# A change to a kernel

A Trainium2 kernel in raw Bass. Each change is traced through the code before it is run; then its result is given, and at the end why.

## The inputs

From the reference program:

~~~python
kernel_name = 'mk_recurrent_d2_jaxref_r8_6437e5'
~~~

The reference program's inputs, by name, type and shape:

~~~text
L0_attn_hidden_states: float32 [4, 1024, 256]
L0_attn_Wq: float32 [256, 256]
L0_attn_bq: float32 [256]
L0_attn_Wk: float32 [128, 256]
L0_attn_bk: float32 [128]
L0_attn_Wv: float32 [128, 256]
L0_attn_bv: float32 [128]
L0_attn_Wo: float32 [256, 256]
L0_attn_bo: float32 [256]
L0_attn_rand_matrix: float32 [8, 16]
L0_ffn_wg: float32 [8, 256]
L0_ffn_w1: float32 [8, 256, 352]
L0_ffn_w2: float32 [8, 176, 256]
L1_attn_Wq: float32 [256, 256]
L1_attn_bq: float32 [256]
L1_attn_Wk: float32 [256, 256]
L1_attn_bk: float32 [256]
L1_attn_Wv: float32 [256, 256]
L1_attn_bv: float32 [256]
L1_attn_Wo: float32 [256, 256]
L1_attn_bo: float32 [256]
L1_ffn_gate_w: float32 [16, 256]
L1_ffn_expert_gate_up: float32 [16, 352, 256]
L1_ffn_expert_down: float32 [16, 256, 176]
L1_ffn_shared_gate_up: float32 [1408, 256]
L1_ffn_shared_down: float32 [256, 704]
L1_ffn_shared_gate_vec: float32 [1, 256]
~~~

## The kernel

This version passes the check below. Parts that the changes do not touch are left out, as marked.

~~~python
from contextlib import ExitStack, contextmanager
import concourse.bass as bass
from concourse import mybir
F32 = mybir.dt.float32
F32R = mybir.dt.float32r
ALU = mybir.AluOpType
ACT = mybir.ActivationFunctionType
AX = mybir.AxisListType
P = 128
BATCH, SEQ, HID = 4, 1024, 256
TOKENS = BATCH * SEQ
TILES = TOKENS // P
KT = HID // P
CHUNK = 512
# ... lines 15 to 74 left out
def new_semaphore(nc, ctx, name):
# ... lines 76 to 78 left out
class Steps:
    def __init__(self, eng, sem):
        self.eng, self.sem, self.n, self.base = eng, sem, 0, 0
    def link(self, ins):
        self.n += 1
        ins.then_inc(self.sem, 1)
        self.eng.wait_ge(self.sem, self.base + self.n)
def three_passes(pe, out, w_hi, w_lo, x_hi, x_lo, kt, first=True, last=True, check=False):
    n = 0
    for k in range(kt):
        for w, x in ((w_hi, x_hi), (w_hi, x_lo), (w_lo, x_hi)):
            ins = pe.matmul(out, w(k), x(k), start=first and n == 0, stop=last and n == 3 * kt - 1,
                            skip_group_check=check)
            n += 1
    return ins
# ... lines 94 to 101 left out
def split_weights(nc, tag, pairs, loads, scale=(), shared=None, blank=None, blanked=None):
    with phase(nc, shared) as (ctx, block):
# ... lines 104 to 116 left out
        def _(dve):
# ... lines 118 to 124 left out
            for n, (raw, hi, lo) in enumerate(pairs):
                dve.wait_ge(hi_done, n + 1)
                dve.tensor_tensor(lo, raw, hi.bitcast(F32), ALU.subtract).then_inc(lo_done, 1)
# ... lines 128 to 163 left out
class Routing:
    def __init__(self, nc, ctx, tag, logits, E, TOP, guard, NT, owned, tile_ids, pos, wts, te):
        T = TILES
        def sb(name, shape, dt=F32):
            return ctx.enter_context(nc.sbuf_tensor(f"{tag}_{name}", shape, dt))
        def sem(name):
            return new_semaphore(nc, ctx, f"{tag}_{name}")
# ... lines 171 to 185 left out
        self.steps, self.shifted, self.soft_done, self.cum_done, self.prefix_done, self.prefix_out, self.rank_done, self.slots_done = (
            sem(x) for x in ("steps", "shifted", "soft_done", "cum_done", "prefix_done", "prefix_out", "rank_done", "slots_done"))
# ... lines 188 to 197 left out
    def pieces(self, dve, bank):
        T, E, TOP = TILES, self.E, self.TOP
# ... lines 200 to 205 left out
        def soften(part):
            if part == 0:
                r.link(dve.tensor_reduce(top[:, :], logits[:, :, 0:E], AX.X, ALU.max))
            if part == 1:
                dve.tensor_tensor(left[:, :, :], logits[:, :, 0:E], over(top[:, :]), ALU.subtract).then_inc(self.shifted, 1)
# ... lines 211 to 244 left out
        def place(part):
# ... lines 246 to 251 left out
            if part == 1:
# ... lines 253 to 256 left out
                r.link(dve.tensor_scalar(whole[:, :], need[:, :], ROUND, ROUND, ALU.add, ALU.subtract))
# ... lines 258 to 269 left out
            if part == 4:
                r.link(dve.tensor_tensor(base[:, :], ends[:, :], need[:, :], ALU.subtract))
                r.link(dve.scalar_tensor_tensor(base[:, :], base[:, :], float(P), self.prefix[:, 0:E], ALU.mult, ALU.add))
            if part == 5:
                r.link(dve.tensor_tensor(cum[:, :, :], cum[:, :, :], used[:, :, :], ALU.subtract))
# ... lines 275 to 293 left out
        def piece(at):
            if at < self.SOFT:
                soften(at)
            elif at < self.SOFT + TOP * self.CHOICE:
                choose(*divmod(at - self.SOFT, self.CHOICE))
            elif at < self.PREFIX - 1:
                add_up(at - self.SOFT - TOP * self.CHOICE)
            elif at < self.PIECES - self.OWNED:
                place(at - (self.PREFIX - 1))
            else:
                owners(at - (self.PIECES - self.OWNED))
# ... lines 305 to 314 left out
def first_attention(nc, a, x_v, x_sb, rows, mean_rstd, xs_dram, logits, w_raw, XT_hi, XT_lo, w_all, bias, cos, sin, rblk, ident,
                    before, every, tile_ids, o_dram, pos, wts, te, sent):
    NQ, NQK, NV = HEADS * D, QK_HEADS * D, KV_HEADS * D
    BATCHED, GROUP, PAIR = 4, 4, 2
    BESIDE, RING = 3 * POS_TILES, RING0
    QUADS, PAIRS = TILES // GROUP, TILES // PAIR
    with phase(nc) as (ctx, block):
        def sem(name):
            return new_semaphore(nc, ctx, f"fa_{name}")
        def sb(name, shape, dt=F32):
            return ctx.enter_context(nc.sbuf_tensor(f"fa_{name}", shape, dt))
        def ps(name, shape, n):
            return [ctx.enter_context(nc.psum_tensor(f"fa_{name}{i}", shape, F32)) for i in range(n)]
# ... lines 328 to 339 left out
        psT, psO = ps("psT", [P, CHUNK], 2), ps("psO", [P, CHUNK], 2)
        psQ, psV, psR, psP = (ps(x, [P, CHUNK], 1)[0] for x in ("psQ", "psV", "psR", "psP"))
        (eps_done, root_done, rstd_done, xn_done, xT_done, hi_done, lo_done, logits_out, whi_done, wlo_done, qk_done, qk_out, v_done,
         v_out, bias_part, rot_parts, rot_done, sq_done, n2_done, norm_done, norm_part, inv_done, rotT_done, rotT_out, p_done, p_out,
         turns_part, turns_done, apart_done, sine_done, sines_done, A_done, centred, weighed_done, sums_done, out_done, ones_done) = (
            sem(x) for x in (
# ... lines 346 to 349 left out
        x_in = [sem(f"x_in{g}") for g in range(QUADS)]
        w_in, ident_in, bias_in, trig_in, rblk_in, sums_in, ids_in = (sem(x) for x in (
            "w_in", "ident_in", "bias_in", "trig_in", "rblk_in", "sums_in", "ids_in"))
        emptied, stored = [sem("emptied0"), sem("emptied1")], [sem("stored0"), sem("stored1")]
# ... lines 354 to 359 left out
        def slots(q):
            return slice(PAIR * q % RING, PAIR * q % RING + PAIR)
# ... lines 362 to 398 left out
        def _(dve):
            route = routing.pieces(dve, psT[0])
# ... lines 401 to 411 left out
            def normalise(q):
                dve.wait_ge(rstd_done, q * PAIR // GROUP + 1)
                for t in range(PAIR * q, PAIR * (q + 1)):
                    dve.tensor_scalar(rows[:, t, :], x_sb[:, t, :], mean_rstd[:, t, 0:1], mean_rstd[:, t, 1:2], ALU.subtract, ALU.mult)\
                       .then_inc(xn_done, 1)
            def low_half(q):
                dve.wait_ge(hi_done, q + 1)
                two = slots(q)
                dve.tensor_tensor(XT_lo[:, two, :], psT[q % 2][:, :].rearrange("p (t n) -> p t n", t=PAIR), XT_hi[:, two, :].bitcast(F32),
                                  ALU.subtract).then_inc(lo_done, 1)
# ... lines 422 to 443 left out
            def whole_turns(t, i, b):
                dve.wait_ge(turns_part, t * 2 + 1)
                dve.tensor_scalar(whole[:, i % 2, :, :], turns[:, i % 2, :, :], ROUND, ROUND, ALU.add, ALU.subtract)\
                   .then_inc(turns_part, 1)
            def fraction(t, i, b):
                dve.wait_ge(turns_part, t * 2 + 2)
                f = turns[:, i % 2, :, :]
                dve.tensor_tensor(f, f, whole[:, i % 2, :, :], ALU.subtract).then_inc(turns_done, 1)
            def differences(t, i, b):
# ... lines 453 to 457 left out
                dve.tensor_tensor(apart[:, i % 2, :, :, :], q4, k4, ALU.subtract).then_inc(apart_done, 1)
# ... lines 459 to 463 left out
            def centre(t, i, b):
                dve.wait_ge(A_done, t + 1)
                dve.tensor_scalar(A[:, i % 2, :, :], A[:, i % 2, :, :], RF / 2.0, None, ALU.subtract).then_inc(centred, 1)
# ... lines 467 to 475 left out
            def beside(n):
# ... lines 477 to 487 left out
                for at in ROUTED.get(n, ()):
                    route(at)
# ... lines 490 to 493 left out
            s.link(dve.tensor_tensor(b_lo[:, :], bias[:, :], b_hi[:, :].bitcast(F32), ALU.subtract))
# ... lines 495 to 497 left out
            dve.tensor_tensor(w_all[1], w_raw[:], w_all[0].bitcast(F32), ALU.subtract).then_inc(wlo_done, 1)
# ... lines 499 to 501 left out
        def _(act):
# ... lines 503 to 506 left out
            def high_half(q):
                act.wait_ge(xT_done, q + 1)
                if PAIR * q >= RING:
                    act.wait_ge(v_done, PAIR * (q + 1) - RING)
                act.activation(XT_hi[:, slots(q), :], psT[q % 2][:, :].rearrange("p (t n) -> p t n", t=PAIR), ACT.Copy)\
                   .then_inc(hi_done, 1)
            def keep_logits(t, i, b):
                if isinstance(t, int) and t < PAIRS:
                    act.wait_ge(v_done, t + 1)
                    act.activation(logits[:, PAIR * t:PAIR * (t + 1), :], psV[:, NV:NV + PAIR * E0].rearrange("p (t e) -> p t e", e=E0),
                                   ACT.Copy).then_inc(logits_out, 1)
            def take_qkv(t, i, b):
# ... lines 519 to 521 left out
                act.activation(qk[:, i % 2, :], psQ[:, 0:NQK], ACT.Copy).then_inc(qk_out, 1)
# ... lines 523 to 525 left out
            def take_v(t, i, b):
                act.wait_ge(v_done, t + 1)
                act.activation(tile_of(v, t), psV[:, 0:NV], ACT.Copy).then_inc(v_out, 1)
            def keep_rotT(t, i, b):
# ... lines 530 to 532 left out
                act.activation(rotT[:, i % 2, :], psR[:, 0:NQK], ACT.Copy).then_inc(rotT_out, 1)
            def keep_p(t, i, b):
# ... lines 535 to 537 left out
                act.activation(p_sb[:, i, :, :].rearrange("p h f -> p (h f)"), psP[:, 0:QK_HEADS * RF], ACT.Copy).then_inc(p_out, 1)
# ... lines 539 to 553 left out
            def take_out(t, i, b):
# ... lines 555 to 557 left out
                act.activation(out[:, i % 2, :], psO[i % 2][:, 0:NQ], ACT.Copy).then_inc(out_done, 1)
# ... lines 559 to 572 left out
            act.activation(w_all[0], w_raw[:], ACT.Copy).then_inc(whi_done, 1)
# ... lines 574 to 604 left out
        def _(pe):
# ... lines 606 to 609 left out
            def transpose(q):
                pe.wait_ge(xn_done, PAIR * (q + 1))
                if q >= 2:
                    pe.wait_ge(lo_done, q - 1)
                for t in range(PAIR * q, PAIR * (q + 1)):
                    for k in range(KT):
                        at = (t - PAIR * q) * HID + k * P
                        ins = pe.transpose(psT[q % 2][:, at:at + P], rows[:, t, k * P:(k + 1) * P], ident[:])
                ins.then_inc(xT_done, 1)
            def project(t, i, b):
# ... lines 620 to 623 left out
                three_passes(pe, psQ[:, 0:NQK], lambda k: x_hi(t, k), lambda k: x_lo(t, k), lambda k: w_all[0][:, k, 0:NQK],
# ... lines 625 to 629 left out
                three_passes(pe, psV[:, 0:NV], lambda k: x_hi(t, k), lambda k: x_lo(t, k), lambda k: w_all[0][:, k, NQK:NQK + NV],
                             lambda k: w_all[1][:, k, NQK:NQK + NV], KT, last=False, check=True)
                ins = pe.matmul(psV[:, 0:NV], ones[:], b_two[:, NQK:NQK + NV], start=False, stop=True, skip_group_check=True)
                if t < PAIRS:
                    for j, s in enumerate(range(PAIR * t, PAIR * (t + 1))):
                        ins = three_passes(pe, psV[:, NV + j * E0:NV + (j + 1) * E0], lambda k: x_hi(s, k), lambda k: x_lo(s, k),
# ... lines 636 to 649 left out
                    ins = pe.matmul(psP[:, k * 64:(k + 1) * 64], rotT[:, i % 2, k * P:(k + 1) * P], rblk[:],
                                    start=k == 0, stop=True, skip_group_check=True)
                ins.then_inc(p_done, 1)
            def sum_groups(t, i, b):
                pe.wait_ge(weighed_done, t + 1)
                if t >= 2:
                    pe.wait_ge(out_done, t - 1)
                for g in range(KV_HEADS):
                    ins = pe.matmul(psO[i % 2][:, 0:NQ], ident[:], weighed[:, i % 2, g, :], start=g == 0, stop=g == KV_HEADS - 1)
                ins.then_inc(sums_done, 1)
            pe.wait_ge(ident_in, 16)
            for n in range(TILES + 12):
                if 0 <= n - 1 < PAIRS:
                    transpose(n - 1)
                if n == PREFIXED:
                    pe.wait_ge(sums_in, 32)
                    pe.wait_ge(lo_done, PAIRS)
                    routing.sum_prefixes(pe, psT[0], before, every)
                if n == 2:
                    pe.wait_ge(wlo_done, 1)
                    pe.wait_ge(bias_part, 4)
                    pe.wait_ge(ones_done, 2)
                    pe.wait_ge(rblk_in, 16)
                for lag, stage in ((2, project), (3, transpose_rotated), (12, sum_groups), (4, random_projection)):
                    if lag <= n < TILES + lag:
                        stage(n - lag, (n - lag) % POS_TILES, (n - lag) // POS_TILES)
class Buffers:
    RAW, SB, XR, YR = 2, 4, 4, 4
    def __init__(self, nc, ctx, tag, arena, OB, OT):
        self.OB = OB
        self.raw, self.wo, self.bo, self.o_st, self.oT, self.s_sb, self.xs, self.ys = spans(
            arena, (self.RAW, WE), (KT, HID), (HID,), (OB, HID), (OT, HID), (self.SB, HID), (self.XR, HID), (self.YR, HID))
        self.wo_in, self.bo_in = new_semaphore(nc, ctx, f"{tag}_wo_in"), new_semaphore(nc, ctx, f"{tag}_bo_in")
        self.raw_in = [new_semaphore(nc, ctx, f"{tag}_raw_in{i}") for i in range(self.RAW)]
        self.staged = [new_semaphore(nc, ctx, f"{tag}_staged{i}") for i in range(OB)]
    def load(self, sp, o_tile, wo_dram, bo_dram, w_dram):
        for t in range(self.OB):
            src = o_tile(t)
            sp.dma_start(self.o_st[:, t, :].rearrange("p (g n) -> p g n", g=src.shape[1]), src).then_inc(self.staged[t], 16)
        sp.dma_start(self.wo, wo_dram).then_inc(self.wo_in, 16)
        for i in range(self.RAW):
            sp.dma_start(self.raw[:, i, :], w_dram[i]).then_inc(self.raw_in[i], 16)
        sp.dma_start(self.bo, bo_dram.partition_broadcast(P)).then_inc(self.bo_in, 16)
class Early(Buffers):
    WB = 3
    def __init__(self, nc, ctx, arena):
        super().__init__(nc, ctx, "early", arena, 4, TILES // E1)
        self.X, = spans(arena, (2, KT, CHUNK))
        self.w_raw, = spans(arena[:, self.RAW * WE:], (MIDS, WT))
        assert 2 * KT * CHUNK <= self.RAW * WE and self.WB * WT <= KT * HID + HID + self.OB * HID + 2 * HID + self.SB * HID
        self.xt_in = [[new_semaphore(nc, ctx, f"early_xt_in{i}_{k}") for k in range(KT)] for i in range(2)]
        self.w_in = [new_semaphore(nc, ctx, f"early_w_in{i}") for i in range(MIDS)]
def project_beside_experts(nc, tag, o_tile, scale, s_keep, s_dram, w_dram, E, NT, te, w_hi, w_lo, xs_dram, ys_dram, ident, bufs,
                           load_first=None, load_last=None, lag=2, rows=None, pos=None, sent=None):
    XR, YR, RAW, OB, SB = bufs.XR, bufs.YR, bufs.RAW, bufs.OB, bufs.SB
    LAG, PAIR, LATER = lag, TILES // E, (lag - 1) // 2
    FIRST = POS_TILES * -(-(E + LAG) // POS_TILES)
    def projected(n):
        return range(PAIR * n, PAIR * (n + 1)) if 0 <= n < E else ()
    with phase(nc) as (ctx, block):
        def sem(name):
            return new_semaphore(nc, ctx, f"{tag}_{name}")
        def sb(name, shape, dt=F32):
            return ctx.enter_context(nc.sbuf_tensor(f"{tag}_{name}", shape, dt))
        def ps(name):
            return [ctx.enter_context(nc.psum_tensor(f"{tag}_{name}{i}", [P, CHUNK], F32)) for i in range(2)]
        x_hi, x_lo = sb("x_hi", [P, 2, HID], F32R), sb("x_lo", [P, 2, HID], F32R)
        h = sb("h", [P, 2, 2 * P])
# ... lines 718 to 724 stand in the diff
            sem(x) for x in ("oT_done", "oT_out", "s_done", "s_out", "hiw_done", "low_done"))
        kept = [sem(f"kept{i}") for i in range(SB)]
        h_blank = sem("h_blank")
        turns_T, turns_Y = [], []
        for n in range(NT + LAG + 4):
            turns_T += [("o", t) for t in projected(n)] + [("x", n - LAG)] * (0 <= n - LAG < NT)
            turns_Y += [("o", t) for t in projected(n - 1)] + [("x", n - LAG - 3)] * (0 <= n - LAG - 3 < NT)
        place_T, place_Y = ({x: k for k, x in enumerate(turns)} for turns in (turns_T, turns_Y))
        assert all(place[k, t] % 2 == t % 2 for place in (place_T, place_Y) for k, t in place if k == "x")
        (xT_done, xhi_done, xlo_done, up_done, silu_done, h_done, hT_done, hhi_done, hlo_done, down_done, y_out) = (
            sem(x) for x in ("xT_done", "xhi_done", "xlo_done", "up_done", "silu_done", "h_done", "hT_done", "hhi_done", "hlo_done",
                             "down_done", "y_out"))
        x_in, stored = [sem(f"x_in{i}") for i in range(XR)], [sem(f"stored{i}") for i in range(YR)]
        @block.sync
        def _(sp):
            def load(t, i, b):
                row = sp.snap(t) if not isinstance(t, int) else t
                if rows is not None and isinstance(t, int) and t == 0:
                    for done in sent:
                        sp.wait_ge(done, 16 * TILES * TOP0 // len(sent))
                if late(t, XR):
                    sp.wait_ge(xT_done, t - (XR - 1))
                sp.dma_start(xs[:, i % XR, :], xs_dram.rearrange("(t p) n -> t p n", p=P)[bass.ds(row, 1)]
                             .rearrange("a p n -> p (a n)")).then_inc(x_in[i % XR], 16)
            def store(t, i, b):
                row = sp.snap(t) if not isinstance(t, int) else t
                sp.wait_ge(y_out, t + 1)
                sp.dma_start(ys_dram.rearrange("(t p) n -> t p n", p=P)[bass.ds(row, 1)].rearrange("a p n -> p (a n)"),
                             ys[:, i % YR, :]).then_inc(stored[i % YR], 16)
            def beside(n):
                if n == FIRST - 1 and load_last is not None:
                    sp.wait_ge(low_done, E)
                    sp.wait_ge(s_out, TILES)
                    for i in range(SB):
                        sp.wait_ge(kept[i], 16 * TILES // SB)
                    load_last(sp)
                w = n - LATER
                if RAW <= w < E:
                    sp.wait_ge(low_done, w - (RAW - 1))
                    sp.dma_start(raw[:, w % RAW, :], w_dram[w]).then_inc(raw_in[w % RAW], 16)
                for t in projected(n):
                    if t < OB:
                        continue
                    sp.wait_ge(oT_done, t - (OB - 1))
                    src = o_tile(t)
                    sp.dma_start(o_st[:, t % OB, :].rearrange("p (g n) -> p g n", g=src.shape[1]), src).then_inc(staged[t % OB], 16)
            if load_first is not None:
                load_first(sp)
            in_steps(sp, (LAG - 2, load), (LAG + XR + 1, store), tiles=NT, first=FIRST, beside=beside)
            for i in range(YR):
                sp.wait_ge(stored[i], 16 * len(range(i, NT, YR)))
        if rows is not None:
            @block.gpsimd
            def _(pool):
                for j in range(LEFT0):
                    pool.wait_ge(oT_done, j * 4 // 3 + 1)
                    send(pool, pos, TOP0, rows, xs_dram, sent, TILES * TOP0 - LEFT0 + j)
        @block.tensor
        def _(pe):
            owners = {}
            def load_owner(t, i, b):
                _, values = nc.values_load_multi_w_load_instructions(te[0:1, t:t + 1], (pe.engine,), min_val=0, max_val=E - 1,
                                                                      skip_runtime_bounds_check_because="a count of ends, cut to E - 1 where it is written")
                owners.clear() if t == 0 else owners.pop(t - 4, None)
                owners[t] = values[0]
            def free(turns, at, x_out, o_out):
                if at >= 2:
                    kind, last = turns[at - 2]
                    pe.wait_ge(x_out if kind == "x" else o_out, last + 1)
# ... lines 794 to 815 stand in the diff
            def up(t, i, b):
                e = owners[t]
                pe.wait_ge(xlo_done, t + 1)
                if t < E:
                    pe.wait_ge(low_done, t + 1)
                if late(t, 2):
                    pe.wait_ge(h_done, t - 1)
                n = 0
                for k in range(KT):
                    for x, w in ((x_hi, w_hi), (x_hi, w_lo), (x_lo, w_hi)):
                        ins = pe.matmul(psU[i % 2][:, 0:WU], x[:, i % 2, k * P:(k + 1) * P],
                                        w[:, bass.ds(e, 1), k * WU:(k + 1) * WU].rearrange("p a n -> p (a n)"),
                                        start=n == 0, stop=n == 3 * KT - 1)
                        n += 1
                ins.then_inc(up_done, 1)
            def transpose_h(t, i, b):
                pe.wait_ge(h_done, t + 1)
                if late(t, 2):
                    pe.wait_ge(hlo_done, t - 1)
                for k in range(2):
                    ins = pe.transpose(psH[i % 2][:, k * P:(k + 1) * P], h[:, i % 2, k * P:(k + 1) * P], ident[:])
                ins.then_inc(hT_done, 1)
            def down(t, i, b):
                e = owners[t]
                pe.wait_ge(hlo_done, t + 1)
                free(turns_Y, place_Y["x", t], y_out, s_out)
                body, rest, start = KT * WU, KT * WU + HID, True
                for x, w, first in ((h_hi[:, i % 2, 0:P], w_hi, body), (h_hi[:, i % 2, 0:P], w_lo, body), (h_lo[:, i % 2, :], w_hi, body),
                                    (h_hi[:, i % 2, P:2 * P], w_hi, rest), (h_hi[:, i % 2, P:2 * P], w_lo, rest)):
                    ins = pe.matmul(psY[i % 2][:, 0:HID], x, w[:, bass.ds(e, 1), first:first + HID].rearrange("p a n -> p (a n)"),
                                    start=start, stop=first == rest and w is w_lo)
                    start = False
                ins.then_inc(down_done, 1)
            for n in range(NT + LAG + 3):
                for j in range(PAIR):
                    for t in projected(n)[j:j + 1]:
                        transpose_o(t)
                    for t in projected(n - 1)[j:j + 1]:
                        project(t)
                for lag, stage in ((LAG, transpose), (LAG + 1, up), (LAG, load_owner), (LAG + 2, transpose_h), (LAG + 3, down)):
                    if lag <= n < NT + lag:
                        stage(n - lag, (n - lag) % POS_TILES, (n - lag) // POS_TILES)
        @block.scalar
        def _(act):
            def x_high(t, i, b):
                act.wait_ge(xT_done, t + 1)
                if late(t, 2):
                    act.wait_ge(up_done, t - 1)
                act.activation(x_hi[:, i % 2, :], psT[i % 2][:, 0:HID], ACT.Copy).then_inc(xhi_done, 1)
            def activate(t, i, b):
                act.wait_ge(up_done, t + 1)
                if late(t, 2):
                    act.wait_ge(hT_done, t - 1)
                act.activation(silu[:, i % 2, :], psU[i % 2][:, 0:MID], ACT.Silu).then_inc(silu_done, 1)
            def h_high(t, i, b):
                act.wait_ge(hT_done, t + 1)
                if late(t, 2):
                    act.wait_ge(down_done, t - 1)
                act.activation(h_hi[:, i % 2, :], psH[i % 2][:, 0:2 * P], ACT.Copy).then_inc(hhi_done, 1)
            def take(t, i, b):
                act.wait_ge(down_done, t + 1)
                if late(t, YR):
                    act.wait_ge(stored[i % YR], (t - i % YR) * 4)
                act.activation(ys[:, i % YR, :], psY[i % 2][:, 0:HID], ACT.Copy).then_inc(y_out, 1)
            def keep(t):
                act.wait_ge(s_out, t + 1)
                act.dma_start(s_dram[t], s_sb[:, t % SB, :]).then_inc(kept[t % SB], 16)
            def beside(n):
                for t in projected(n):
# ... lines 885 to 891 stand in the diff
                    act.activation(w_hi[:, w, :], raw[:, w % RAW, :], ACT.Copy).then_inc(hiw_done, 1)
# ... lines 893 to 898 stand in the diff
                    act.wait_ge(kept[i], 16 * TILES // SB)
        @block.vector
        def _(dve):
            def x_low(t, i, b):
                dve.wait_ge(xhi_done, t + 1)
                if late(t, 2):
                    dve.wait_ge(up_done, t - 1)
                dve.tensor_tensor(x_lo[:, i % 2, :], psT[i % 2][:, 0:HID], x_hi[:, i % 2, :].bitcast(F32), ALU.subtract)\
                   .then_inc(xlo_done, 1)
            def gated(t, i, b):
                dve.wait_ge(silu_done, t + 1)
                def twice(x):
                    return x.unsqueeze(1).broadcast_to([P, 2, REST])
                both = h[:, i % 2, P:2 * P].rearrange("p (c n) -> p c n", c=2)[:, :, 0:REST]
                dve.tensor_tensor(both, twice(silu[:, i % 2, P:MID]), twice(psU[i % 2][:, MID + P:WU]), ALU.mult)
                dve.tensor_tensor(h[:, i % 2, 0:P], silu[:, i % 2, 0:P], psU[i % 2][:, MID:MID + P], ALU.mult).then_inc(h_done, 1)
            def h_low(t, i, b):
                dve.wait_ge(hhi_done, t + 1)
                if late(t, 2):
                    dve.wait_ge(down_done, t - 1)
                dve.tensor_tensor(h_lo[:, i % 2, :], psH[i % 2][:, 0:P], h_hi[:, i % 2, 0:P].bitcast(F32), ALU.subtract)
# ... lines 920 to 927 stand in the diff
                            dve.wait_ge(sent[m % len(sent)], 16 * (m // len(sent) + 1))
                    if s_keep is None and t >= SB:
                        dve.wait_ge(kept[t % SB], t // SB * 16)
                    dst = s_sb[:, t % SB, :] if s_keep is None else s_keep[:, t, :]
                    dve.scalar_tensor_tensor(dst, psY[place_Y["o", t] % 2][:, 0:HID], scale, bo, ALU.mult, ALU.add).then_inc(s_out, 1)
                w = n - LATER
                if 0 <= w < E:
# ... lines 935 to 940 stand in the diff
def gather(pool, y_dram, pos, dst, tile, TOP, got):
    for k in range(TOP):
        pool.indirect_dma_start(dst[:, k, :], None, y_dram, bass.IndirectOffsetOnAxis(pos[:, tile, k:k + 1], 0)).then_inc(got, 16)
def gate_and_project(nc, y_dram, pos, wts, got, x_sb, s_sb, x1_dram, mean_rstd, logits, w_qk, w_vr, bias_qk, bias_v, ident,
                     qk_dram, v_dram, xt_dram, first_slot, first_in, zeroed, shared=None):
    BUFS, RING, KEPT = 4, 3, 8
    R, BASE, QK_LAG = len(got), 8, 5
    assert BUFS == TPC == QK_TILES and R == BUFS
    NV = HID + RW1
    with phase(nc, shared) as (ctx, block):
        def sem(name):
            return new_semaphore(nc, ctx, f"gp_{name}")
        def sb(name, shape, dt=F32):
            return ctx.enter_context(nc.sbuf_tensor(f"gp_{name}", shape, dt))
        def ps(name, shape, n):
            return [ctx.enter_context(nc.psum_tensor(f"gp_{name}{i}", shape, F32)) for i in range(n)]
        y, c = sb("y", [P, R, TOP0, HID]), sb("c", [P, BUFS, HID])
        XT_hi, XT_lo = sb("XT_hi", [P, KT, RING, CHUNK], F32R), sb("XT_lo", [P, KT, RING, CHUNK], F32R)
        XT = sb("XT", [P, KT, RING, CHUNK])
        v_st = sb("v_st", [P, BUFS, HEADS, VW])
        qk_hi, qk_lo = sb("qk_hi", [P, BUFS, CHUNK], F32R), sb("qk_lo", [P, BUFS, CHUNK], F32R)
        psT, psV, psK = ps("psT", [P, HID], 2), ps("psV", [P, CHUNK], 2), ps("psK", [P, CHUNK], BUFS)
        count, aggr_step = tile_statistics(nc, ctx, "ln1", x_sb, mean_rstd)
        (first_done, comb_done, gate_done, mul_done, sum_done, eps_done, root_done, rstd_done, xn_done, xT_done, hi_done, lo_done,
         v_done, v_out, logits_out, pads_done, qk_done, qkhi_out, qklo_out, xT_out) = (
            sem(x) for x in ("first_done", "comb_done", "gate_done", "mul_done", "sum_done", "eps_done", "root_done", "rstd_done",
                             "xn_done", "xT_done", "hi_done", "lo_done", "v_done", "v_out", "logits_out", "pads_done", "qk_done",
                             "qkhi_out", "qklo_out", "xT_out"))
        x1_stored = [sem(f"x1_stored{i}") for i in range(KEPT)]
        saved = [sem(f"saved{i}") for i in range(RING)]
        v_stored = [sem(f"v_stored{i}") for i in range(BUFS)]
        qk_stored = [sem(f"qk_stored{i}") for i in range(BUFS)]
        def steps(*stages):
            for n in range(TILES + max(lag for lag, _ in stages)):
                for lag, stage in stages:
                    if lag <= n < TILES + lag:
                        stage(n - lag)
        def columns(XT, t, k=slice(None)):
            return XT[:, k, t // TPC % RING, t % TPC * P:t % TPC * P + P]
        @block.gpsimd
        def _(pool):
            for b in range(BUFS):
                pool.memset(v_st[:, b, :, D:VW], 1.0).then_inc(pads_done, 1)
            def rows(t):
                if t >= R:
                    pool.wait_ge(comb_done, t - R + 1)
                gather(pool, y_dram, pos, y[:, t % R, :, :], t, TOP0, got[t % R])
            def product(t):
                pool.wait_ge(gate_done, t + 1)
                pool.tensor_tensor(s_sb[:, t, :], s_sb[:, t, :], c[:, t % BUFS, :], ALU.mult).then_inc(mul_done, 1)
            steps((0, rows), (2, product))
        @block.vector
        def _(dve):
            def combine(t):
                dve.wait_ge(first_done, t + 1)
                a = c[:, t % BUFS, :]
                dve.scalar_tensor_tensor(a, y[:, t % R, 1, :], wts[:, t, 1:2], a, ALU.mult, ALU.add).then_inc(comb_done, 1)
            def residual(t):
                dve.wait_ge(mul_done, t + 1)
                dve.tensor_tensor(x_sb[:, t, :], s_sb[:, t, :], x_sb[:, t, :], ALU.add).then_inc(sum_done, 1)
                dve.wait_ge(sum_done, t + 1)
                count(dve, t)
                if t % TPC == TPC - 1:
                    some = mean_rstd[:, t - TPC + 1:t + 1, 1]
                    dve.wait_ge(aggr_step, t + 1)
                    dve.tensor_scalar(some, some, EPS, None, ALU.add).then_inc(eps_done, 1)
            def inverse_root(t):
                if t % TPC == TPC - 1:
                    some = mean_rstd[:, t - TPC + 1:t + 1, 1]
                    dve.wait_ge(root_done, t // TPC + 1)
                    dve.reciprocal(some, some).then_inc(rstd_done, 1)
            def normalise(t):
                dve.wait_ge(rstd_done, t // TPC + 1)
                dve.wait_ge(x1_stored[t % KEPT], 16 * (t // KEPT + 1))
                dve.tensor_scalar(x_sb[:, t, :], x_sb[:, t, :], mean_rstd[:, t, 0:1], mean_rstd[:, t, 1:2], ALU.subtract, ALU.mult)\
                   .then_inc(xn_done, 1)
            def low_half(t):
                dve.wait_ge(hi_done, t + 1)
                dve.tensor_tensor(columns(XT_lo, t), psT[t % 2][:].rearrange("p (k n) -> p k n", k=KT),
                                  columns(XT_hi, t).bitcast(F32), ALU.subtract).then_inc(lo_done, 1)
# ... lines 1021 to 1026 left out
            def qk_low_half(k):
# ... lines 1028 to 1031 left out
                dve.scalar_tensor_tensor(qk_lo[:, m, :], psK[m][:], bias_qk[:, m:m + 1], qk_hi[:, m, :].bitcast(F32),
                                         ALU.add, ALU.subtract).then_inc(qklo_out, 1)
# ... lines 1034 to 1037 left out
        def _(act):
            def first(t):
# ... lines 1040 to 1042 left out
                act.activation(c[:, t % BUFS, :], y[:, t % R, 0, :], ACT.Copy, scale=wts[:, t, 0:1]).then_inc(first_done, 1)
# ... lines 1044 to 1051 left out
            def keep_logits(t):
                act.wait_ge(v_done, t + 1)
                act.wait_ge(v_out, t + 1)
                act.activation(logits[:, t, :], psV[t % 2][:, HID:NV], ACT.Copy).then_inc(logits_out, 1)
            def high_half(t):
# ... lines 1057 to 1061 left out
                act.activation(columns(XT, t), psT[t % 2][:].rearrange("p (k n) -> p k n", k=KT), ACT.Copy).then_inc(xT_out, 1)
                act.wait_ge(xT_out, t + 1)
                act.activation(columns(XT_hi, t), columns(XT, t), ACT.Copy).then_inc(hi_done, 1)
# ... lines 1065 to 1070 left out
            act.activation(first_slot[1].rearrange("p h (t n) -> p (h t) n", n=P), ident[:, :].unsqueeze(1).broadcast_to([P, GH * POS_TILES, P]),
                           ACT.Copy, scale=0.0).then_inc(zeroed, 1)
# ... lines 1073 to 1075 left out
        def _(pe):
            def transpose(t):
# ... lines 1078 to 1080 left out
                for k in range(KT):
                    ins = pe.transpose(psT[t % 2][:, k * P:(k + 1) * P], x_sb[:, t, k * P:(k + 1) * P], ident[:])
                ins.then_inc(xT_done, 1)
            def values_and_logits(t):
# ... lines 1085 to 1087 left out
                three_passes(pe, psV[t % 2][:, 0:NV], lambda k: columns(XT_hi, t, k), lambda k: columns(XT_lo, t, k),
                             lambda k: w_vr[0][:, k, :], lambda k: w_vr[1][:, k, :], KT).then_inc(v_done, 1)
            def features(k):
# ... lines 1091 to 1095 left out
                three_passes(pe, psK[m][:], lambda j: w_qk[0][:, j, m * P:(m + 1) * P],
# ... lines 1097 to 1133 left out
def shared_and_gate(nc, tag, w_dram, xt_dram, y_dram, pos, wts, got, sig, x_dram, s_dram, out_dram, early, shared=None):
    NM = MIDS
    with phase(nc, shared) as (ctx, block):
        def sem(name):
            return new_semaphore(nc, ctx, f"{tag}_{name}")
        def sb(name, shape, dt=F32):
            return ctx.enter_context(nc.sbuf_tensor(f"{tag}_{name}", shape, dt))
# ... lines 1141 to 1149 left out
        psY = [ctx.enter_context(nc.psum_tensor(f"{tag}_psY{i}", [P, TPC, HID], F32)) for i in range(2)]
        w_in, xt_in = early.w_in, early.xt_in
        g_in, stored = ([[sem(f"{n}{i}_{q}") for q in range(TPC)] for i in range(2)] for n in ("g_in", "stored"))
        (hiw_done, low_done, up_done, silu_done, h_done, hi_done, lo_done, down_done, y_done, first_done, part_done, comb_done,
         gate_done, mul_done, sum_done, xhi_done, xlo_done) = (sem(x) for x in (
             "hiw_done", "low_done", "up_done", "silu_done", "h_done", "hi_done", "lo_done", "down_done", "y_done", "first_done",
             "part_done", "comb_done", "gate_done", "mul_done", "sum_done", "xhi_done", "xlo_done"))
# ... lines 1157 to 1159 left out
        def _(sp):
            def features(g):
                if g >= 2:
                    sp.wait_ge(xlo_done, (g - 1) * KT)
# ... lines 1164 to 1204 left out
        def _(act):
            def weights(w):
                act.wait_ge(w_in[w], 16)
                act.activation(w_hi[:, w, :], raw[:, w, :], ACT.Copy).then_inc(hiw_done, 1)
            def features_high(g, k):
# ... lines 1210 to 1212 left out
                act.activation(X_hi[:, g % 2, k, :], X[:, g % 2, k, :], ACT.Copy).then_inc(xhi_done, 1)
# ... lines 1214 to 1220 left out
            def high(g, j):
# ... lines 1222 to 1226 left out
                act.activation(h_hi[some, b, :], h[some, b, :], ACT.Copy).then_inc(hi_done, 1)
            def first(t):
# ... lines 1229 to 1231 left out
                act.activation(c[:, t % TPC, :], y[:, t % R, 0, :], ACT.Copy, scale=wts[:, t, 0:1]).then_inc(first_done, 1)
# ... lines 1233 to 1253 left out
        def _(dve):
            def weights(w):
                dve.wait_ge(hiw_done, w + 1)
                dve.tensor_tensor(w_lo[:, w, :], raw[:, w, :], w_hi[:, w, :].bitcast(F32), ALU.subtract).then_inc(low_done, 1)
            def features_low(g, k):
                dve.wait_ge(xhi_done, g * KT + k + 1)
                dve.tensor_tensor(X_lo[:, g % 2, k, :], X[:, g % 2, k, :], X_hi[:, g % 2, k, :].bitcast(F32), ALU.subtract)\
                   .then_inc(xlo_done, 1)
# ... lines 1262 to 1268 left out
            def low(g, j):
# ... lines 1270 to 1273 left out
                if j < NM - 1:
                    dve.tensor_tensor(h_lo[:, b, :], h[:, b, :], h_hi[:, b, :].bitcast(F32), ALU.subtract).then_inc(lo_done, 1)
                else:
                    dve.tensor_tensor(h_hi[HALF:P, b, :], h[0:HALF, b, :], h_hi[0:HALF, b, :].bitcast(F32), ALU.subtract)\
# ... lines 1278 to 1284 left out
            def collect(t):
                dve.wait_ge(y_done, t // TPC + 1)
                a = c[:, t % TPC, :]
                dve.scalar_tensor_tensor(a, psY[t // TPC % 2][:, t % TPC, :], sig[:, t:t + 1], a, ALU.mult, ALU.add)\
# ... lines 1289 to 1319 left out
        def _(pe):
            def up(g, j):
# ... lines 1322 to 1324 left out
                if j == 0:
                    pe.wait_ge(xlo_done, (g + 1) * KT)
                if n >= 2:
                    pe.wait_ge(h_done, n - 1)
                for half, out in ((0, psG[b]), (1, psU[b]))[:2 if j < NM - 1 else 1]:
                    col = lambda k: (half * KT + k) * P
                    ins = three_passes(pe, out[:, :], lambda k: w_hi[:, j, col(k):col(k) + P], lambda k: w_lo[:, j, col(k):col(k) + P],
                                       lambda k: X_hi[:, g % 2, k, :], lambda k: X_lo[:, g % 2, k, :], KT)
                ins.then_inc(up_done, 1)
            def down(g, j):
# ... lines 1335 to 1338 left out
                for m in range(TPC):
                    if j == NM - 1:
                        for w, last in ((w_hi, False), (w_lo, True)):
                            ins = pe.matmul(psY[g % 2][:, m, :], h_hi[:, b, m * P:(m + 1) * P], w[:, j, 2 * KT * P:WT],
                                            start=False, stop=last, skip_group_check=True)
                        continue
                    ins = three_passes(pe, psY[g % 2][:, m, :], lambda k: h_hi[:, b, m * P:(m + 1) * P],
# ... lines 1346 to 1363 left out
def causal_attention(nc, qk_dram, v_dram, ident, mask_row, m_dram, ao_dram, logits, before, every, tile_ids, pos, wts, te,
                     sig, rows, xs_dram, sent, early, o_tile, wo_dram, bo_dram, w_dram, first_slot, first_in):
    SLOTS, PTS, LAG = 3, 3, 2
    with phase(nc) as (ctx, block):
        def sem(name):
            return new_semaphore(nc, ctx, f"ca_{name}")
        def sb(name, shape, dt=F32):
            return ctx.enter_context(nc.sbuf_tensor(f"ca_{name}", shape, dt))
# ... lines 1372 to 1383 left out
        NS = len(steps)
# ... lines 1385 to 1403 left out
        psO = ctx.enter_context(nc.psum_tensor("ca_psO", [P, CHUNK], F32))
        psX = ctx.enter_context(nc.psum_tensor("ca_psX", [P, CHUNK], F32))
        (ones_done, zeros_done, filled, unit_done, unit_out, whole_done, mT_done, m_neg, mhi_done, mlo_done, s_done, exp_done, cut_done, pv_done,
         ot_out, oT_done, sum_done, o_out, m_kept, blank_done) = (sem(x) for x in (
             "ones_done", "zeros_done", "filled", "unit_done", "unit_out", "whole_done", "mT_done", "m_neg", "mhi_done", "mlo_done",
             "s_done", "exp_done", "cut_done", "pv_done", "ot_out", "oT_done", "sum_done", "o_out", "m_kept", "blank_done"))
        stack_in = [first_in] + [sem(f"stack_in{i}") for i in range(1, SLOTS)]
        m_in = [sem(f"m_in{i}") for i in range(SLOTS)]
        ao_stored = [sem("ao_stored0"), sem("ao_stored1")]
        routing = Routing(nc, ctx, "r1", logits, E1, TOP1, 0.0, SLOTS1, 5, tile_ids, pos, wts, te)
        PIECES, PREFIX = routing.PIECES, routing.PREFIX
        FRONT = PREFIX % NS + NS - WHOLE + 1
# ... lines 1416 to 1419 left out
        gate_done = sem("gate_done")
        def piece_at(n, s):
            at = n * NS + s + FRONT
            return at if at < PIECES else None
# ... lines 1424 to 1431 left out
        def _(sp):
# ... lines 1433 to 1435 left out
            def pull(n):
                slot = n % SLOTS
                if n >= SLOTS:
                    sp.wait_ge(s_done, (n - SLOTS + 1) * (GH * NS))
# ... lines 1440 to 1507 left out
        def _(dve):
# ... lines 1509 to 1530 left out
            def negate(n):
# ... lines 1532 to 1538 left out
                dve.tensor_tensor(m_lo[:, :], m_f[:, :], m_hi[:, :].bitcast(F32), ALU.subtract).then_inc(mlo_done, 1)
            def slot_of_last(n):
                dve.wait_ge(s_done, (n - 1) * (GH * NS) + 1)
# ... lines 1542 to 1567 left out
            for at in range(FRONT):
                route(at)
# ... lines 1570 to 1581 left out
        def _(act):
            def collect(n, c):
# ... lines 1584 to 1586 left out
                act.activation(OT[:, :], psO[:, :], ACT.Copy).then_inc(ot_out, 1)
            def exps(n):
                for s, (c, kt, off) in enumerate(steps):
                    if n * NS + s >= PTS:
                        act.wait_ge(pv_done, n * NS + s - (PTS - 1))
                    for h in range(GH):
                        act.wait_ge(s_done, n * (GH * NS) + GH * s + h + 1)
# ... lines 1594 to 1605 left out
        def _(pe):
# ... lines 1607 to 1622 left out
            def scores(n, s, h):
# ... lines 1624 to 1627 left out
                pe.matmul(psS[tile % BANKS][:, off:CHUNK], KS[slot][:, h, kt * P:(kt + 1) * P],
                          QS[slot][:, h, c * CHUNK + off:(c + 1) * CHUNK], start=True, stop=True).then_inc(s_done, 1)
# ... lines 1630 to 1690 left out
def build(nc, a, out):
# ... lines 1692 to 1708 left out
    with Scope() as top:
        top.callback(top.clear, nc)
        def sb(ctx, name, shape, dt=F32):
            return ctx.enter_context(nc.sbuf_tensor(name, shape, dt))
# ... lines 1713 to 1722 left out
        with ExitStack() as held:
# ... lines 1724 to 1727 left out
            before, every = sb(held, "before", [P, P]), sb(held, "every", [P, P])
            tile_ids = sb(held, "tile_ids", [1, SLOTS1])
            with ExitStack() as first:
# ... lines 1731 to 1743 left out
                with Scope() as c2:
# ... lines 1745 to 1749 left out
                    bufs = Buffers(nc, c2, "late", room[:, :], OB0, OT0)
                    project_beside_experts(nc, "f0", o_tile0, SHARE, s0, None, a["ffn0"], E0, SLOTS0, te[0], w_hi, w_lo, xs_dram[0],
                                           ys_dram[0], ident, bufs, lambda sp: bufs.load(sp, o_tile0, a["wo0"], a["bo0"], a["ffn0"]), lag=E0 + 1,
# ... lines 1753 to 1855 left out
~~~

## The check

Each version is built for the chip and then run in the instruction-level simulator with its race detector on. The run must end, and the outputs must be finite and agree with the reference within bounds. A version can fail by a data race, a semaphore race, a deadlock, NaN or inf, wrong values, a read of memory that it has not written, or a refusal by the build. The simulator fills memory that was never written with NaN and refuses most reads of bytes that still belong to an earlier tile. The race detector takes semaphore waits and drains, with what follows from them, as order. Queue order serves between TensorE's matmuls and transposes, except in the row-tile case below; on another engine it does not order a compute instruction's write after an earlier compute instruction's read, whatever the distance. It also counts as data races, when nothing orders them, two engines on one PSUM bank and 32-partition quadrant, reads included; two matmuls from different row tiles of one tiling mode into one bank and quadrant; and two Pool instructions in which different Q7 cores both read or both write the same 16 partitions, the cores being counted from each operand's start partition. A wait on an engine's compute instruction covers its earlier compute instructions. Most reads of SBUF or PSUM bytes last written under another tensor's name are refused, padding included.

## Change 1, to the kernel above

~~~diff
--- before.py
+++ after.py
@@ -718,7 +718,9 @@
         silu = sb("silu", [P, 2, MID])
         h_hi, h_lo = sb("h_hi", [P, 2, 2 * P], F32R), sb("h_lo", [P, 2, P], F32R)
         xs, ys, raw, wo, bo = bufs.xs, bufs.ys, bufs.raw, bufs.wo, bufs.bo
-        o_st, oT, s_sb = bufs.o_st, bufs.oT, bufs.s_sb
+        o_st, oT_hi, s_sb = bufs.o_st, sb("oT_hi", [P, PAIR, HID], F32R), bufs.s_sb
+        oT_lo, wo_hi, wo_lo = sb("oT_lo", [P, PAIR, HID], F32R), sb("wo_hi", [P, KT, HID], F32R), sb("wo_lo", [P, KT, HID], F32R)
+        wohi_done, wolo_done, olo_done = (sem(x) for x in ("wohi_done", "wolo_done", "olo_done"))
         wo_in, bo_in, raw_in, staged = bufs.wo_in, bufs.bo_in, bufs.raw_in, bufs.staged
         psT, psU, psH, psY = ps("psT"), ps("psU"), ps("psH"), ps("psY")
         oT_done, oT_out, s_done, s_out, hiw_done, low_done = (
@@ -794,22 +796,22 @@
             def transpose_o(t):
                 at = place_T["o", t]
                 pe.wait_ge(staged[t % OB], t // OB * 16 + 16)
-                free(turns_T, at, xlo_done, oT_out)
+                free(turns_T, at, xlo_done, olo_done)
                 for k in range(KT):
                     ins = pe.transpose(psT[at % 2][:, k * P:(k + 1) * P], o_st[:, t % OB, k * P:(k + 1) * P], ident[:])
                 ins.then_inc(oT_done, 1)
             def project(t):
                 at = place_Y["o", t]
                 if t == 0:
-                    pe.wait_ge(wo_in, 16)
-                pe.wait_ge(oT_out, t + 1)
+                    pe.wait_ge(wolo_done, 1)
+                pe.wait_ge(olo_done, t + 1)
                 free(turns_Y, at, y_out, s_out)
-                for k in range(KT):
-                    ins = pe.matmul(psY[at % 2][:, 0:HID], oT[:, t % PAIR, k * P:(k + 1) * P], wo[:, k, :], start=k == 0, stop=k == KT - 1)
-                ins.then_inc(s_done, 1)
+                three_passes(pe, psY[at % 2][:, 0:HID], lambda k: oT_hi[:, t % PAIR, k * P:(k + 1) * P],
+                             lambda k: oT_lo[:, t % PAIR, k * P:(k + 1) * P], lambda k: wo_hi[:, k, :], lambda k: wo_lo[:, k, :], KT)\
+                    .then_inc(s_done, 1)
             def transpose(t, i, b):
                 pe.wait_ge(x_in[i % XR], (t - i % XR) * 4 + 16)
-                free(turns_T, place_T["x", t], xlo_done, oT_out)
+                free(turns_T, place_T["x", t], xlo_done, olo_done)
                 for k in range(KT):
                     ins = pe.transpose(psT[i % 2][:, k * P:(k + 1) * P], xs[:, i % XR, k * P:(k + 1) * P], ident[:])
                 ins.then_inc(xT_done, 1)
@@ -885,7 +887,7 @@
                     act.wait_ge(oT_done, t + 1)
                     if t >= PAIR:
                         act.wait_ge(s_done, t - PAIR + 1)
-                    act.activation(oT[:, t % PAIR, :], psT[place_T["o", t] % 2][:, 0:HID], ACT.Copy).then_inc(oT_out, 1)
+                    act.activation(oT_hi[:, t % PAIR, :], psT[place_T["o", t] % 2][:, 0:HID], ACT.Copy).then_inc(oT_out, 1)
                 w = n - LATER
                 if 0 <= w < E:
                     act.wait_ge(raw_in[w % RAW], w // RAW * 16 + 16)
@@ -893,6 +895,8 @@
                 for t in projected(n - 2):
                     if s_keep is None:
                         keep(t)
+            act.wait_ge(wo_in, 16)
+            act.activation(wo_hi[:, :, :], wo, ACT.Copy).then_inc(wohi_done, 1)
             in_steps(act, (LAG, x_high), (LAG + 1, activate), (LAG + 2, h_high), (LAG + 3, take), tiles=NT, first=FIRST, beside=beside)
             if s_keep is None:
                 for i in range(SB):
@@ -920,8 +924,19 @@
                 low = slice(P // 2, P)
                 dve.tensor_tensor(h_hi[low, i % 2, P:2 * P], psH[i % 2][low, P:2 * P], h_hi[low, i % 2, P:2 * P].bitcast(F32), ALU.subtract)\
                    .then_inc(hlo_done, 1)
+            def low_o(t):
+                dve.wait_ge(oT_out, t + 1)
+                if t >= PAIR:
+                    dve.wait_ge(s_done, t - PAIR + 1)
+                dve.tensor_tensor(oT_lo[:, t % PAIR, :], psT[place_T["o", t] % 2][:, 0:HID], oT_hi[:, t % PAIR, :].bitcast(F32),
+                                  ALU.subtract).then_inc(olo_done, 1)
             def beside(n):
+                if n == 0:
+                    for t in projected(n):
+                        low_o(t)
                 for t in projected(n - 1):
+                    if t + PAIR in projected(n):
+                        low_o(t + PAIR)
                     dve.wait_ge(s_done, t + 1)
                     if rows is not None:
                         for m in range(TOP0 * t, TOP0 * (t + 1)):
@@ -935,6 +950,8 @@
                     dve.wait_ge(hiw_done, w + 1)
                     dve.tensor_tensor(w_lo[:, w, :], raw[:, w % RAW, :], w_hi[:, w, :].bitcast(F32), ALU.subtract).then_inc(low_done, 1)
             dve.memset(h[:, :, P:2 * P], 0.0).then_inc(h_blank, 1)
+            dve.wait_ge(wohi_done, 1)
+            dve.tensor_tensor(wo_lo[:, :, :], wo, wo_hi[:, :, :].bitcast(F32), ALU.subtract).then_inc(wolo_done, 1)
             dve.wait_ge(h_blank, 1)
             dve.wait_ge(bo_in, 16)
             in_steps(dve, (LAG, x_low), (LAG + 1, gated), (LAG + 2, h_low), tiles=NT, first=FIRST, beside=beside)
~~~

### Trace

1. The diff in order.
 - Allocation: `oT` of the arena is replaced by new `oT_hi`, `oT_lo` `[P, PAIR, HID]`. New `wo_hi`, `wo_lo` `[P, KT, HID]` are added, all F32R. New semaphores are `wohi_done`, `wolo_done`, `olo_done`.
 - PE: `transpose_o` and `transpose` free `psT` on `olo_done`. `project` waits `wolo_done` and `olo_done` and runs `three_passes` into `psY`.
 - ACT: `beside` writes `oT_hi`; before `in_steps`, `wo_in` is awaited and `wo_hi` is written.
 - DVE: new `low_o` writes `oT_lo`. `beside` calls it for all tiles of step 0, then for `t + PAIR` ahead of each output. `wo_lo` is written before `in_steps`.

2. Space. Each pair `oT_hi`/`oT_lo` costs 2·PAIR·1024 bytes per partition and `wo_hi`/`wo_lo` cost 2·2048 bytes. With PAIR = 4 that is 12 KiB, with PAIR = 2 it is 8 KiB. `Buffers` still reserves `oT` in the arena, so nothing is given back. E0, WE, the arena and the other residents are in left-out lines, so the total cannot be formed. This stays a residual risk, not a finding.

3. Operand legality. `act.activation(wo_hi[:, :, :], wo, ACT.Copy)` has the form of the weights' copy: F32 SBUF in, F32R SBUF out. `low_o` reads one PSUM input and one SBUF input, within the limit of one PSUM tensor input that the Trainium skill's PSUM page gives for VectorE. `wo_lo` reads two SBUF inputs that both start at partition 0, so the cross-quadrant hazard does not arise. Each matmul has a stationary of 128 columns and 256 output columns, 1 KiB of one bank. Both operands are F32R, all written by rounding copies or subtractions into F32R tiles.

4. Accumulation. With KT = 2, `three_passes` issues six matmuls. `start` is true at n = 0 and `stop` at n = 5. The terms are hi·hi, hi·lo and lo·hi with `w(k)` from `oT` and `x(k)` from `wo`: the same product as before minus lo·lo. The returned last instruction carries `s_done`. The group has its bank to itself because `free(turns_Y, ...)` still stands. The values stay finite and close.

5. `wo` data. Does anyone read `wo` before it lands? ACT waits `wo_in` at 16, writes `wo_hi`, increments `wohi_done`. DVE waits `wohi_done` at 1, reads `wo` and `wo_hi`, increments `wolo_done`. PE at t = 0 waits `wolo_done` at 1, which brings ACT's write with it through DVE. Later projects follow on the same queue. The removed PE wait on `wo_in` is thereby covered.

6. Overwrite of `wo` by `load_last`. SP waits `s_out` at TILES first. Those DVE increments come after the `wo_lo` instruction and after `wohi_done`, so both readers of `wo` have finished. The arena's `oT` span is no longer touched by these engines, so that reuse loses a hazard rather than gaining one.

7. `psT` banks. Take PAIR = 4 as an example. Tile 0 is in bank 0: PE `oT_done` 1, ACT reads, `oT_out` 1, DVE waits `oT_out >= 1`, reads, `olo_done` 1. Can ACT and DVE meet on one bank? ACT on tile 1 reads bank 1 while DVE reads bank 0. ACT reaches bank 0 again for tile 2 only after `transpose_o(2)`, which waits `olo_done >= 1`. An "x" turn goes through the same `free`: an earlier "o" needs `olo_done`, an earlier "x" needs `xlo_done`, both last readers. The parity assertion keeps `psT[i % 2]` consistent. No bank is shared in time.

8. Slots of `oT_hi` and `oT_lo`. Tile 4 reuses slot 0. ACT waits `s_done >= 1`, and project(0) itself waited `olo_done >= 1`, so both PE's and DVE's reads of slot 0 are over. DVE waits the same `s_done` for `oT_lo`. Tile 31 waits `s_done >= 28`, the same relation. `project(t)` waits `olo_done >= t + 1`, and DVE had waited `oT_out >= t + 1`, so both halves are written.

9. Deadlock at the start. ACT stops on `wo_in` before anything else; does SP need ACT for that DMA? `load_first` is called before `in_steps`, and `load` issues `wo` with no wait. Where `load_first` is absent the load was issued earlier, and the old PE wait needed it just as much. PE meanwhile does tiles 0 and 1, then needs `olo_done >= 1`. DVE in `beside(0)` runs `low_o` 0 to 3, each needing only ACT's copy. PE completes tiles 2 and 3.

10. Deadlock at step 1. PE order is T4, P0, T5, P1, T6, P2, T7, P3. T4 needs `olo_done` 3, P0 needs 1. `s_done` 1 and `oT_done` 5 release ACT's copy 4, then DVE's `low_o(4)`, then DVE's output 0. T5 needs `olo_done` 4. T6 needs 5, given by `low_o(4)`, which precedes output 0 on DVE. P2 needs `s_out` 1, given after `low_o(4)` and not after `low_o(5)`. The pattern repeats. At n = E, `t + PAIR in projected(n)` is false for all, so DVE only outputs. All 32 tiles get `low_o` once: the first PAIR at n = 0, the others in order, so `olo_done` counts tiles.

11. Deadlock through `sent` and weights. Pool waits `oT_done`, and DVE waits `sent` before output t. `low_o(t + PAIR)` is issued before that wait, so the transposes up to about t + PAIR + 2 can proceed while DVE waits. The previous coupling through `s_out` was no looser. LEFT0 is left out. For weights, SP at w waits `low_done` w − 1, which DVE gives two steps earlier. With expert tiles alongside, `beside` must precede the stages already for ACT's copies to release PE; `in_steps` itself is left out. In the first call `lag=E0 + 1` keeps projections and expert transposes apart.

12. Weighing. The riskiest new access is DVE's `low_o` reading `psT` while PE wants the bank back. It is closed by `free(turns_T, at, xlo_done, olo_done)` together with `dve.wait_ge(oT_out, t + 1)`. Orders, counts and cycles close. Only the unseen SBUF total, a build refusal, is left as a possibility. The forecast is a pass.

Verdict before the run: it passes the check (chance of passing: 80 in 100).

### Result

The version passed the check. It also gave the right result on a Trainium2 chip.

## Why change 1 passed

A near version deadlocked:

~~~text
DeadlockException: Deadlock detected!
simulate(): machine quiescent with 18 timeline(s) still parked — deadlock:
  Core 0: ACT waits for PE, PE waits for DVE, DVE waits for ACT.
  The program has branches, so an instruction said to be still to come may never run.
  Core 0: ACT is stuck at I-8973 (Activation, kernel.py:890): f0_s_done (Sem226) is 2 and must be >= 3. PE I-4498 (Matmult, kernel.py:90) would add 1, but comes 5 instructions after I-4493, where PE is stuck; 29 more instructions would add to it.
[cut]
~~~

From that version to this one:

~~~diff
--- before.py
+++ after.py
@@ -925,12 +925,17 @@
                 dve.tensor_tensor(h_hi[low, i % 2, P:2 * P], psH[i % 2][low, P:2 * P], h_hi[low, i % 2, P:2 * P].bitcast(F32), ALU.subtract)\
                    .then_inc(hlo_done, 1)
+            def low_o(t):
+                dve.wait_ge(oT_out, t + 1)
+                if t >= PAIR:
+                    dve.wait_ge(s_done, t - PAIR + 1)
+                dve.tensor_tensor(oT_lo[:, t % PAIR, :], psT[place_T["o", t] % 2][:, 0:HID], oT_hi[:, t % PAIR, :].bitcast(F32),
+                                  ALU.subtract).then_inc(olo_done, 1)
             def beside(n):
-                for t in projected(n):
-                    dve.wait_ge(oT_out, t + 1)
-                    if t >= PAIR:
-                        dve.wait_ge(s_done, t - PAIR + 1)
-                    dve.tensor_tensor(oT_lo[:, t % PAIR, :], psT[place_T["o", t] % 2][:, 0:HID], oT_hi[:, t % PAIR, :].bitcast(F32),
-                                      ALU.subtract).then_inc(olo_done, 1)
+                if n == 0:
+                    for t in projected(n):
+                        low_o(t)
                 for t in projected(n - 1):
+                    if t + PAIR in projected(n):
+                        low_o(t + PAIR)
                     dve.wait_ge(s_done, t + 1)
                     if rows is not None:
~~~

The easiest place to break is the order of work on DVE within one step. PE runs `transpose_o` and `project` alternately, and `project(2)` calls `free(turns_Y, at, y_out, s_out)`, so it needs `s_out` 1. That comes only from DVE's output of tile 0.

The near version ran the low halves of all of `projected(n)` before any output. Its message shows ACT at the `oT_hi` copy with `f0_s_done` 2 and 3 needed, so t = PAIR + 2. PE is stuck 5 instructions before the matmul that would add 1. With six matmuls per projection, that is the first of `project(2)`. The message does not name DVE's wait. Likely it is `dve.wait_ge(oT_out, t + 1)` for that same tile, ahead of output 0. ACT, PE and DVE then form the reported ring.

Here `if t + PAIR in projected(n): low_o(t + PAIR)` stands ahead of output t only. `low_o(PAIR)` needs `s_done` 1, and output 0 follows at once. That gives `project(2)` its `s_out` 1, then `s_done` 3, then ACT's copy. The `low_o(t)` calls at n == 0 need no `s_done`, because t < PAIR.

The rule is from the code: the engines' queues must admit an order that meets every wait. The run on the chip was also right.

The trace in hindsight. Step 10 decided it: "P2 needs `s_out` 1, given after `low_o(4)` and not after `low_o(5)`" is exactly what the near version violates. Step 12 names the `psT` bank as riskiest, though the nearby failure was the DVE order that step 10 had closed.

The pass settles the space total that step 2 left open. It also settles the left-out `in_steps` and LEFT0 of step 11. Step 9's claim that an absent `load_first` means an earlier load rested on left-out lines. Using PAIR = 4 was an assumption, and the near run's stop at `s_done` 2 fits it, since PAIR = 2 would not stop there.

To carry over. When an added stage on one engine looks ahead by a ring of PAIR slots, check that its per-tile calls alternate with the outputs that free the accumulator banks; batching a whole step ahead of the first output can close a ring of waits.
